# A change to a kernel

A Trainium2 kernel in raw Bass. Each change is traced through the code before it is run; then its result is given, and at the end why.

## The inputs

From the reference program:

~~~python
kernel_name = 'mk_audio_tower_d1_tok_audfeat512_r4_6cce78'
~~~

The reference program's inputs, by name, type and shape:

~~~text
x: float32 [64, 750, 128]
L0_tok_W: float32 [128, 2048]
L0_tok_b: float32 [128]
L0_attn_gamma: float32 [128]
L0_attn_beta: float32 [128]
L0_attn_wq1: float32 [512, 128]
L0_attn_wqd: float32 [512, 3]
L0_attn_wk1: float32 [512, 128]
L0_attn_wkd: float32 [512, 3]
L0_attn_wv1: float32 [512, 128]
L0_attn_wvd: float32 [512, 3]
L0_attn_wout: float32 [128, 512]
L0_ffn_gate_weight: float32 [16, 128]
L0_ffn_w1: float32 [16, 512, 128]
L0_ffn_w2: float32 [16, 128, 512]
~~~

## The kernel

This version passes the check below. Parts that the changes do not touch are left out, as marked.

~~~python
from contextlib import ExitStack
import concourse.bass as bass
from concourse import mybir
F32 = mybir.dt.float32
BF16 = mybir.dt.bfloat16
I32 = mybir.dt.int32
U32 = mybir.dt.uint32
ALU = mybir.AluOpType
ACT = mybir.ActivationFunctionType
AXX = mybir.AxisListType.X
B, T, D = 64, 750, 128
P, S = 16, 8
NT = 93
MR = NT + 1
H, DH = 8, 64
E, F = 16, 512
EPS = 1e-5
GB = 4
NG = B // GB
GT = GB * NT
QB = H * DH // 128
NBLK = 3 * QB
CAP = B * NT + 128
ROWS = E * CAP + 128
NTILE = (2 * B * NT + E * 127) // 128
FB = F // 128
ESTRIDE = 32
C_IOTA, C_BASE, C_TILE, C_BLK, C_REP, C_END = 0, E, 2 * E, 2 * E + 1, 2 * E + 1 + GB, 2 * E + 1 + GB + 128
def build(nc, x, w_tok, b_tok, gamma, beta, wq, wk, wv, cq, ck, cv, w_out, w_gate, w1, w2,
          c_ident, c_bias, c_tri, c_misc, out):
    rows = nc.dram_tensor("expert_rows", [ROWS, D], F32, kind="Internal").ap()
    ctx = ExitStack()
    with ctx:
        def sb(name, shape, dt=F32):
            return ctx.enter_context(nc.sbuf_tensor(name, shape, dt))
        def sem(name):
            return ctx.enter_context(nc.semaphore(name))
# ... lines 38 to 47 left out
        ident = sb("ident", [128, 128])
# ... lines 49 to 56 left out
        tokT = sb("tokT", [D, GT])
        resid = sb("resid", [NT, B * D])
        stat = sb("stat", [NT, GB, 6])
        mv = sb("mv", [NT, GB, 2])
        veps = sb("veps", [NT, GB])
        rstd = sb("rstd", [NT, GB])
        xn = sb("xn", [NT, GB, D])
# ... lines 64 to 69 left out
        prob = sb("prob", [NT, 2, 4, NT])
        probT = sb("probT", [NT, 2, 4, NT])
        rden = sb("rden", [NT, 2, 4])
        attn = sb("attn", [NT, H * DH])
        attnT = sb("attnT", [128, QB, NT])
        stat2 = sb("stat2", [NT, GB, 6])
        mv2 = sb("mv2", [NT, GB, 2])
        veps2 = sb("veps2", [NT, GB])
        rstd2 = sb("rstd2", [NT, GB])
        hn = [sb(f"hn{u}", [NT, GB, D]) for u in range(2)]
        hnT = sb("hnT", [D, GT])
# ... lines 81 to 87 left out
        egap = sb("egap", [NT, GB])
        wts = sb("wts", [NT, 2, GB])
        wden = sb("wden", [NT, GB])
# ... lines 91 to 103 left out
        NX, NO = 4, 4
# ... lines 105 to 122 left out
        ps = [ctx.enter_context(nc.psum_tensor(f"ps{i}", [128, 512], F32)) for i in range(3)]
        psTok, psP = ps[0], ps[1:3]
        psS = ctx.enter_context(nc.psum_tensor("psS", [128, 2, 512], F32))
        psO = ctx.enter_context(nc.psum_tensor("psO", [128, 2, 512], F32))
        psV = ctx.enter_context(nc.psum_tensor("psV", [128, 512], F32))
# ... lines 128 to 130 left out
        psHn = psO[:, 1, 0:GT]
# ... lines 132 to 141 left out
        tok_mm, tok_evac, tok_tr, res_evac = sem("tok_mm"), sem("tok_evac"), sem("tok_tr"), sem("res_evac")
        ln_stat, ln_mv, ln_veps, ln_rstd, xn_ready = (
            sem("ln_stat"), sem("ln_mv"), sem("ln_veps"), sem("ln_rstd"), sem("xn_ready"))
        xnT_tr, xnT_evac = sem("xnT_tr"), sem("xnT_evac")
        proj_mm, tap2_done, tap1_done, conv_done = (
            sem("proj_mm"), sem("tap2_done"), sem("tap1_done"), sem("conv_done"))
        v_tr, v_evac, s_mm, max_done, shift_done, exp_done = (
            sem("v_tr"), sem("v_evac"), sem("s_mm"), sem("max_done"), sem("shift_done"), sem("exp_done"))
        p_tr, p_evac, pv_mm, den_done, norm_done = (
            sem("p_tr"), sem("p_evac"), sem("pv_mm"), sem("den_done"), sem("norm_done"))
        a_tr, a_evac, out_mm, res_add = sem("a_tr"), sem("a_evac"), sem("out_mm"), sem("res_add")
        ln2_stat, ln2_mv, ln2_veps, ln2_rstd, hn_ready = (
            sem("ln2_stat"), sem("ln2_mv"), sem("ln2_veps"), sem("ln2_rstd"), sem("hn_ready"))
        hnT_tr, hnT_evac, gate_mm, logit_copy, top_done, topi_done, idxf_done = (
            sem("hnT_tr"), sem("hnT_evac"), sem("gate_mm"), sem("logit_copy"), sem("top_done"),
            sem("topi_done"), sem("idxf_done"))
        hot_done, mask_done, gap_done, egap_done, wden_done, w0_done, w1_done = (
            sem("hot_done"), sem("mask_done"), sem("gap_done"), sem("egap_done"), sem("wden_done"),
            sem("w0_done"), sem("w1_done"))
        rank_mm, pos_done, base_done, sel_done, slotf_done, slot_done, wsel_done, rw_done = (
            sem("rank_mm"), sem("pos_done"), sem("base_done"), sem("sel_done"), sem("slotf_done"), sem("slot_done"),
            sem("wsel_done"), sem("rw_done"))
        rwT_tr, rwT_evac = sem("rwT_tr"), sem("rwT_evac")
        scattered = sem("scattered")
        dve_step, tcol_ready, table_mm, table_ready, tail_ready, tails_out = (
            sem("dve_step"), sem("tcol_ready"), sem("table_mm"), sem("table_ready"), sem("tail_ready"), sem("tails_out"))
        xs_in = [sem(f"xs_in{k}") for k in range(NX)]
        xs_tr, xs_evac, up_mm, silu_done, sum_mm = (
            sem("xs_tr"), sem("xs_evac"), sem("up_mm"), sem("silu_done"), sem("sum_mm"))
        w_ready, tile_sum, part_tr, part_evac, mean_ready, down_mm, y_evac, y_rep, ymix_ready = (
# ... lines 172 to 176 left out
        def heads(psum, width):
            return psum[:NT, :, 0:4 * width].rearrange("p a (h c) -> p a h c", c=width)
        def wait(eng, s, value):
            if isinstance(value, int) and value <= 0:
                return
            eng.wait_ge(s, value)
        passed = sem("passed")
        def wait_apart(eng, s, value):
            wait(eng, s, value)
            if not isinstance(value, int):
                eng.sem_inc(passed, 1)
        class Stage:
            def __init__(self, on):
                self.tok, self.norm, self.proj, self.attn, self.gate, self.scat = on
                self.last = self.gate
        def stages(t):
            return Stage([0 <= t - k < NG for k in range(6)])
        FULL = Stage([True] * 6)
        LOOP_FROM, LOOP_PAIRS = 6, (NG - 6) // 2
        LAST_T = NG + 4
        def run(eng, step):
            for t in range(LOOP_FROM):
                step(t, t % 2, stages(t))
            with eng.Fori(0, LOOP_PAIRS) as r:
                for t in range(LOOP_FROM, LOOP_FROM + 2):
                    step(r * 2 + t, t % 2, FULL)
            for t in range(LOOP_FROM + 2 * LOOP_PAIRS, LAST_T + 1):
                step(t, t % 2, stages(t))
        PROJ = {(s, half_): (3 * s,) if half_ == 0 else (3 * s + 1, 3 * s + 2) for s in range(GB) for half_ in range(2)}
        def tails(eng, first):
            for e in range(first, E, 2):
                start = eng.value_load(taili[0:1, e:e + 1], min_val=0, max_val=E * CAP)
                eng.dma_start(rows[bass.ds(start, 128), :], zeros[:, :]).then_inc(tails_out, 16)
        block = ctx.enter_context(nc.Block())
        @block.sync
        def _(sp):
            sp.dma_start(xbuf[0][:].rearrange("p b r m -> p (b r m)"), x[:, bass.ds(0, GB * S * MR)]).then_inc(x_in[0], 16)
            sp.dma_start(xbuf[1][:].rearrange("p b r m -> p (b r m)"), x[:, bass.ds(GB * S * MR, GB * S * MR)]).then_inc(x_in[1], 16)
            for dst, src in ((wqkv[:, 0:QB, :], wq), (wqkv[:, QB:2 * QB, :], wk), (wqkv[:, 2 * QB:, :], wv),
                             (taps[:, 0:QB, :], cq), (taps[:, QB:2 * QB, :], ck), (taps[:, 2 * QB:, :], cv),
                             (wout[:, :, :], w_out), (wgate[:, :], w_gate)):
                sp.dma_start(dst, src).then_inc(proj_w_in, 16)
            with sp.Fori(0, (NG - 2) // 2) as r:
                for u in range(2):
                    sp.wait_ge(tok_mm, r * 2 + (u + 1))
                    sp.dma_start(xbuf[u][:].rearrange("p b r m -> p (b r m)"),
                                 x[:, bass.ds((r * 2 + (u + 2)) * (GB * S * MR), GB * S * MR)]).then_inc(x_in[u], 16)
            sp.wait_ge(tok_mm, NG)
            for u in range(2):
                sp.dma_start(w2s[2 + u], w2[:, 2 + u, :, :]).then_inc(late_w_in, 16)
            sp.wait_ge(zeros_ready, 1)
            sp.dma_start(rows[E * CAP:ROWS, :], zeros[:, :]).then_inc(zero_tile_out, 16)
            sp.wait_ge(tail_ready, 1)
            tails(sp, 0)
            sp.wait_ge(table_ready, 1)
            sp.wait_ge(scattered, 16 * 2 * B)
            sp.wait_ge(zero_tile_out, 16)
            sp.wait_ge(tails_out, 16 * E)
            def fetch(i, k):
                start = sp.value_load(tab[0:1, bass.ds(i, 1)], min_val=0, max_val=E * CAP)
                wait(sp, xs_tr, i - (NX - 1))
                sp.dma_start(xs[k][:, :], rows[bass.ds(start, 128), :]).then_inc(xs_in[k], 16)
            for k in range(NX):
                fetch(k, k)
# ... lines 241 to 243 left out
            with sp.Fori(0, NG // NO) as r:
                for u in range(NO):
                    sp.wait_ge(out_add, r * NO + (u + 1))
                    sp.dma_start(out[bass.ds((r * NO + u) * GB, GB), :, :].rearrange("b t d -> t b d"),
                                 osb[u][:, :].rearrange("t (b d) -> t b d", d=D)).then_inc(out_done[u], 16)
            for u in range(NO):
                sp.wait_ge(out_done[u], 16 * (NG // NO))
        @block.tensor
        def _(pe):
            pe.wait_ge(tok_w_in, 16)
            pe.wait_ge(small_in, 16 * 7)
            def tok_taps(t, u, first, count):
                if first == 0:
                    wait(pe, x_in[u], (t - u) * 8 + 16)
                    wait(pe, tok_evac, t)
                for p in range(first, first + count):
                    r, m = p % S, p // S
                    mm = nc.tensor.matmul(psTok[:, 0:GT], wtok[:, p, :], xbuf[u][:, :, r, m:m + NT],
                                          start=(p == 0), stop=(p == P - 1))
                if first + count == P:
                    mm.then_inc(tok_mm, 1)
            def proj(t, u, f, k):
                if k == 0:
                    wait(pe, xnT_evac, t - 1)
                    if isinstance(t, int) and t == 2:
                        pe.wait_ge(proj_w_in, 16 * 8)
                if k == 1 and f.norm:
                    wait(pe, res_evac, t)
                if k == 4 and f.norm:
                    wait(pe, xnT_evac, t)
                wait(pe, conv_done, (t - 2) * NBLK + (k - 1))
                nc.tensor.matmul(psP[(k + 1) % 2][:, 0:GT], wqkv[:, k, :], xnT[u][:, :], start=True,
                                 stop=True).then_inc(proj_mm, 1)
            def step(t, u, f):
                for s in range(GB):
                    n = (t - 3) * GB + s
                    prev = f.attn and s > 0 or f.last and s == 0
                    if prev:
                        pe.wait_ge(exp_done, n)
                        for a in range(2):
                            for hh in range(4):
# ... lines 285 to 287 left out
                    if f.attn:
                        if s == 0:
                            pe.wait_ge(conv_done, (t - 2) * NBLK)
                        wait(pe, a_evac, n - 1)
                        for j in range(QB):
                            mm = nc.tensor.transpose(psV[:NT, j * 128:(j + 1) * 128],
                                                     qkv[1 - u][:, 2 * QB + j, s, :], ident[:, :])
                        mm.then_inc(v_tr, 1)
                    if f.tok:
                        tok_taps(t, u, 4 * s, 2)
                    if f.attn:
                        if s == 0 and isinstance(t, int) and t == 3:
                            pe.wait_ge(bias_cast, 3)
                        wait(pe, p_evac, n * 2)
                        for a in range(2):
                            nc.tensor.matmul(psS[:NT, a, 0:4 * NT], ident16[:NT, :NT], bias[:, a, :],
# ... lines 304 to 311 left out
                    if prev:
                        pe.wait_ge(p_evac, n * 2)
                        pe.wait_ge(v_evac, n)
                        wait(pe, norm_done, n - 1)
                        wait(pe, res_add, n - 1)
                        if f.gate and s == 2:
                            wait(pe, hnT_evac, t - 3)
                        if f.gate and s == 3:
                            wait(pe, logit_copy, t - 3)
                        if f.scat and s == 0:
                            wait(pe, pos_done, t - 4)
                        for h in range(H):
                            mm = nc.tensor.matmul(psO[:NT, h // 4, (h % 4) * (DH + 1):(h % 4 + 1) * (DH + 1)],
                                                  probT[:, h % 2, h // 2, :], vrow[(s + 1) % 2][:, h, :],
                                                  start=True, stop=True)
                        mm.then_inc(pv_mm, 1)
                    if f.tok:
                        tok_taps(t, u, 4 * s + 2, 1)
                    if f.norm and s == 0:
                        wait(pe, tok_evac, t)
                        wait(pe, conv_done, (t - 2) * NBLK)
                        for b in range(GB):
                            mm = nc.tensor.transpose(psP[0][:NT, b * D:(b + 1) * D], tokT[:, b * NT:(b + 1) * NT],
                                                     ident[:, :])
                        mm.then_inc(tok_tr, 1)
                    if f.norm and s == 1:
                        wait(pe, xn_ready, t)
                        wait(pe, conv_done, (t - 2) * NBLK + 3)
                        for b in range(GB):
                            mm = nc.tensor.transpose(psP[1][:, b * NT:(b + 1) * NT], xn[:, b, :], ident[:NT, :NT])
                        mm.then_inc(xnT_tr, 1)
                    if f.proj:
                        for k in PROJ.get((s, 0), ()):
                            proj(t, u, f, k)
                    if f.attn and prev:
                        pe.wait_ge(v_evac, n + 1)
                    if f.scat and s == 0:
                        wait(pe, rw_done, t - 4)
                        wait(pe, a_evac, n - 1 if prev else B)
                        mm = nc.tensor.transpose(psRT, rw[:, :, :].rearrange("p b e -> p (b e)"),
                                                 ident[:NT, :NT])
                        if not prev:
                            mm.then_inc(rwT_tr, 1)
                    if prev:
                        pe.wait_ge(norm_done, n)
                        for j in range(QB):
                            mm = nc.tensor.transpose(psV[:, j * NT:(j + 1) * NT], attn[:, j * 128:(j + 1) * 128],
                                                     ident[:NT, :NT])
                        mm.then_inc(a_tr, 1)
                    if f.tok:
                        tok_taps(t, u, 4 * s + 3, 1)
                    if f.gate and s == 1:
                        wait(pe, hn_ready, t - 3)
                        for b in range(GB):
                            mm = nc.tensor.transpose(psHn[:, b * NT:(b + 1) * NT], hn[u][:, b, :],
                                                     ident[:NT, :NT])
                        mm.then_inc(hnT_tr, 1)
                    if f.gate and s == 2:
                        wait(pe, hnT_evac, t - 3)
                        for b in range(GB):
                            mm = nc.tensor.matmul(psGate[:, b * E:(b + 1) * E], hnT[:, b * NT:(b + 1) * NT],
                                                  wgate[:, :], start=True, stop=True)
                        mm.then_inc(gate_mm, 1)
# ... lines 375 to 379 left out
                            nc.tensor.matmul(psRank[:, (b + 1) * E:].rearrange("p (b e) -> p b e", e=E), ones16[:, :NT], later,
                                             start=False, stop=(b == GB - 2))
                        for b in range(GB):
                            mm = nc.tensor.matmul(psTot, ones16[:, :], mask[:, b * E:(b + 1) * E],
                                                  start=(b == 0), stop=(b == GB - 1))
                        mm.then_inc(rank_mm, 1)
                    if f.proj:
                        for k in PROJ.get((s, 1), ()):
                            proj(t, u, f, k)
                    if prev:
                        pe.wait_ge(a_evac, n)
                        if f.gate and s == 3:
                            wait(pe, base_done, t - 3)
                        for j in range(QB):
                            mm = nc.tensor.matmul(psWout, attnT[:, j, :], wout[:, j, :],
# ... lines 395 to 403 left out
            def turn(i, k, first=False):
                pe.wait_ge(xs_in[k], (i - k) * (16 // NX) + 16)
                if not first:
                    pe.wait_ge(xs_evac, i - 1)
                nc.tensor.transpose(psS[:, k % 2, 0:128], xs[k][:, :], ident[:, :]).then_inc(xs_tr, 1)
            def up(i, k, first=False):
                pe.wait_ge(w_ready, i + 1)
                pe.wait_ge(xs_evac, i + 1)
                if not first:
                    pe.wait_ge(silu_done, i - 1)
                for j in range(FB):
                    mm = nc.tensor.matmul(psO[:, k % 2, j * 128:(j + 1) * 128], wtile[k % 2][:, j * 128:(j + 1) * 128],
                                          xsT[k % 2][:, :], start=True, stop=True)
                mm.then_inc(up_mm, 1)
# ... lines 418 to 453 left out
            def mix(g, u):
                pe.wait_ge(rstage_done, g + 1)
                wait(pe, out_add, g - (NO - 1))
                nc.tensor.matmul(psOut[u], rstage[u][:, :], ymix[:, :, :].rearrange("p b d -> p (b d)"),
                                 start=True, stop=True).then_inc(mix_mm, 1)
# ... lines 459 to 464 left out
        def _(ac):
            ac.dma_start(wtok[:, :, :], w_tok).then_inc(tok_w_in, 16)
            for dst, src in ((btok[:, :], b_tok), (ident[:, :], c_ident), (gam[:, :], gamma), (bet[:, :], beta),
                             (bias32[:, :], c_bias), (tri32[:, :], c_tri), (misc[:, :], c_misc)):
                ac.dma_start(dst, src).then_inc(small_in, 16)
            ac.wait_ge(small_in, 16 * 7)
            def tap2(t, u, k):
                wait(ac, proj_mm, (t - 2) * NBLK + (k + 1))
                if k == 0 and isinstance(t, int) and t == 2:
                    ac.wait_ge(taps_ready, 1)
                nc.scalar.activation(qkv[u][:, k, :, :], psP[(k + 1) % 2][:, 0:GT].rearrange("p (b n) -> p b n", n=NT),
                                     ACT.Copy, scale=taps[:, k, 2:3]).then_inc(tap2_done, 1)
            def step(t, u, f):
                for s in range(GB):
                    n = (t - 3) * GB + s
                    prev = f.attn and s > 0 or f.last and s == 0
                    if prev:
                        wait(ac, pv_mm, n - 1)
                        for a in range(2):
                            ac.wait_ge(p_tr, n * 2 - 1 + a)
                            nc.scalar.activation(probT[:, a, :, :].rearrange("p h n -> p (h n)"),
                                                 psS[:NT, a, 0:4 * NT], ACT.Copy).then_inc(p_evac, 1)
                    if f.attn:
                        ac.wait_ge(v_tr, n + 1)
                        wait(ac, pv_mm, n - 1)
                        if isinstance(t, int) and t == 3 and s == 0:
                            ac.wait_ge(vones_ready, 2)
                        nc.scalar.activation(vrow[s % 2][:, :, 0:DH],
                                             psV[:NT, :].rearrange("p (h d) -> p h d", d=DH), ACT.Copy)\
                            .then_inc(v_evac, 1)
                    if f.norm and s == 0:
                        wait(ac, tok_tr, t)
                        nc.scalar.activation(resid[:, bass.ds((t - 1) * (GB * D), GB * D)], psP[0][:NT, :],
                                             ACT.Copy).then_inc(res_evac, 1)
                    if f.norm and s == 1:
                        wait(ac, xnT_tr, t)
                        nc.scalar.activation(xnT[1 - u][:, :], psP[1][:, 0:GT], ACT.Identity, bias=bet[:, 0:1],
                                             scale=gam[:, 0:1]).then_inc(xnT_evac, 1)
                    if f.proj:
                        for k in PROJ.get((s, 0), ()):
                            tap2(t, u, k)
                    if f.scat and s == 0:
                        if prev:
                            ac.wait_ge(a_tr, n)
                        else:
                            ac.wait_ge(rwT_tr, 1)
                        nc.scalar.activation(rwT[:, bass.ds((t - 5) * NT, NT)], psRT, ACT.Copy).then_inc(rwT_evac, 1)
                    if prev:
                        ac.wait_ge(a_tr, n)
                        wait(ac, out_mm, n - 1)
                        nc.scalar.activation(attnT[:, :, :].rearrange("p j n -> p (j n)"), psV[:, 0:GT],
                                             ACT.Copy).then_inc(a_evac, 1)
                    if f.attn:
                        ac.wait_ge(shift_done, n + 1)
                        flat = prob[:, :, :, :].rearrange("p a h n -> p (a h n)")
                        nc.scalar.activation(flat, flat, ACT.Exp).then_inc(exp_done, 1)
                    if f.gate and s == 1:
                        wait(ac, hnT_tr, t - 3)
                        nc.scalar.activation(hnT[:, :], psHn, ACT.Copy).then_inc(hnT_evac, 1)
                    if f.gate and s == 2:
                        wait(ac, gap_done, t - 3)
                        nc.scalar.activation(egap[:, :], gap[:, :], ACT.Exp).then_inc(egap_done, 1)
                    if f.proj:
                        for k in PROJ.get((s, 1), ()):
                            tap2(t, u, k)
                    if f.tok and s == GB - 1:
                        wait(ac, tok_mm, t + 1)
                        wait(ac, tok_tr, t)
                        nc.scalar.activation(tokT[:, :], psTok[:, 0:GT], ACT.Identity,
                                             bias=btok[:, 0:1]).then_inc(tok_evac, 1)
            run(ac, step)
            ac.wait_ge(tail_ready, 1)
            tails(ac, 1)
            def silu(i, k, first=False):
                ac.wait_ge(up_mm, i + 1)
                if not first:
                    ac.wait_ge(tile_sum, i - 1)
                nc.scalar.activation(act[k][:, :], psO[:, k, :], ACT.Silu).then_inc(silu_done, 1)
            def xs_copy(i, k, first=False):
                ac.wait_ge(xs_tr, i + 1)
                if not first:
                    ac.wait_ge(up_mm, i - 1)
                nc.scalar.activation(xsT[k][:, :], psS[:, k, 0:128], ACT.Copy).then_inc(xs_evac, 1)
            xs_copy(0, 0, True)
            xs_copy(1, 1, True)
# ... lines 550 to 559 left out
            def stage(g, u):
                wait(ac, mix_mm, g - (NO - 1))
                nc.scalar.activation(rstage[u][:, :], rwT[:, bass.ds(g * NT, NT)], ACT.Copy).then_inc(rstage_done, 1)
# ... lines 563 to 569 left out
        def _(dve):
# ... lines 571 to 577 left out
            nc.vector.tensor_scalar(taps[:, 0:QB, :], taps[:, 0:QB, :], float(DH) ** -0.5, None,
                                    ALU.mult).then_inc(taps_ready, 1)
            dve.wait_ge(taps_ready, 1)
            dve.wait_ge(rwzero_ready, 1)
            dve.wait_ge(consts_ready, 1)
            def conv(t, u, k):
                src = psP[(k + 1) % 2][:, 0:GT].rearrange("p (b n) -> p b n", n=NT)
                dst = qkv[u][:, k, :, :]
                wait(dve, tap2_done, (t - 2) * NBLK + (k + 1))
                nc.vector.scalar_tensor_tensor(dst[:, :, 1:NT], src[:, :, 0:NT - 1], taps[:, k, 1:2], dst[:, :, 1:NT],
                                               ALU.mult, ALU.add).then_inc(tap1_done, 1)
                wait(dve, tap1_done, (t - 2) * NBLK + (k + 1))
                nc.vector.scalar_tensor_tensor(dst[:, :, 2:NT], src[:, :, 0:NT - 2], taps[:, k, 0:1], dst[:, :, 2:NT],
                                               ALU.mult, ALU.add).then_inc(conv_done, 1)
            def norm(g, src, stat, mv, dst, s_stat, s_mv, s_rstd, rstd, s_done):
                for b in range(GB):
                    i = nc.vector.bn_stats(stat[:, b, :], src(b))
                i.then_inc(s_stat, 1)
                wait_apart(dve, s_stat, g + 1)
                for b in range(GB):
                    i = nc.vector.bn_aggr(mv[:, b, :], stat[:, b, :])
                i.then_inc(s_mv, 1)
                wait(dve, s_rstd, g + 1)
                for b in range(GB):
                    i = nc.vector.tensor_scalar(dst[:, b, :], src(b), mv[:, b, 0:1], rstd[:, b:b + 1],
                                                ALU.subtract, ALU.mult)
                i.then_inc(s_done, 1)
            def step(t, u, f):
                for s in range(GB):
                    n = (t - 3) * GB + s
                    prev = f.attn and s > 0 or f.last and s == 0
                    if f.attn:
                        dve.wait_ge(s_mm, n + 1)
                        nc.vector.tensor_reduce(rmax[:, :, :], heads(psS, NT), AXX, ALU.max).then_inc(max_done, 1)
                        dve.wait_ge(max_done, n + 1)
                        wait(dve, p_tr, n * 2)
                        nc.vector.tensor_tensor(prob[:, :, :, :], heads(psS, NT),
                                                rmax[:, :, :].unsqueeze(3).broadcast_to([NT, 2, 4, NT]),
                                                ALU.subtract).then_inc(shift_done, 1)
                    if prev:
                        o = heads(psO, DH + 1)
                        dve.wait_ge(pv_mm, n)
                        nc.vector.reciprocal(rden[:, :, :], o[:, :, :, DH]).then_inc(den_done, 1)
                        dve.wait_ge(den_done, n)
                        wait(dve, a_tr, n - 1)
                        nc.vector.tensor_tensor(attn[:, :].rearrange("p (a h d) -> p a h d", a=2, d=DH),
                                                o[:, :, :, 0:DH],
                                                rden[:, :, :].unsqueeze(3).broadcast_to([NT, 2, 4, DH]),
                                                ALU.mult).then_inc(norm_done, 1)
                    if f.norm and s == 0:
                        wait(dve, res_evac, t)
                        norm(t - 1, lambda b: resid[:, bass.ds((t - 1) * (GB * D) + b * D, D)], stat, mv, xn,
                             ln_stat, ln_mv, ln_rstd, rstd, xn_ready)
                    if f.gate and s == 1:
                        wait(dve, res_add, (t - 3) * GB)
                        wait(dve, scattered, (t - 5) * (16 * 2 * GB))
                        norm(t - 4, lambda b: resid[:, bass.ds((t - 4) * (GB * D) + b * D, D)], stat2, mv2, hn[u],
                             ln2_stat, ln2_mv, ln2_rstd, rstd2, hn_ready)
                    if f.gate and s == 2:
                        route(t - 4)
                    if f.gate and s == 3:
                        place(t - 4, u)
                    if f.proj:
                        for half_ in range(2):
                            for k in PROJ.get((s, half_), ()):
                                conv(t, u, k)
                    if prev:
                        dve.wait_ge(out_mm, n)
                        res = resid[:, bass.ds((n - 1) * D, D)]
                        nc.vector.tensor_tensor(res, psWout, res, ALU.add).then_inc(res_add, 1)
            def route(g):
                wait(dve, gate_mm, g + 1)
                nc.vector.tensor_copy(logit[:, :, :].rearrange("p b e -> p (b e)"), psGate).then_inc(logit_copy, 1)
                wait_apart(dve, logit_copy, g + 1)
                for b in range(GB):
                    i = nc.vector.max(top[:, b, :], logit[:, b, :])
                i.then_inc(top_done, 1)
                wait_apart(dve, top_done, g + 1)
                for b in range(GB):
                    i = nc.vector.max_index(topi[:, b, :], top[:, b, :], logit[:, b, :])
                i.then_inc(topi_done, 1)
                nc.vector.tensor_tensor(gap[:, :], top[:, :, 1], top[:, :, 0], ALU.subtract).then_inc(gap_done, 1)
                wait(dve, topi_done, g + 1)
                nc.vector.tensor_copy(idxf[:, :, :], topi[:, :, 0:2].rearrange("p b k -> p k b")).then_inc(idxf_done, 1)
                wait(dve, idxf_done, g + 1)
                nc.vector.tensor_tensor(hot[:, :, :], iota.unsqueeze(1).broadcast_to([NT, 2 * GB, E]),
                                        idxf[:, :, :].rearrange("p k b -> p (k b)").unsqueeze(2)
                                        .broadcast_to([NT, 2 * GB, E]), ALU.is_equal).then_inc(hot_done, 1)
                wait(dve, hot_done, g + 1)
                nc.vector.tensor_tensor(mask[:, :].rearrange("p (b e) -> p b e", e=E), hot[:, 0:GB, :],
                                        hot[:, GB:, :], ALU.add).then_inc(mask_done, 1)
            def place(g, u):
                wait(dve, egap_done, g + 1)
                nc.vector.tensor_scalar(wden[:, :], egap[:, :], 1.0, None, ALU.add).then_inc(wden_done, 1)
                wait(dve, rank_mm, g + 1)
                was = base[u]
                nc.vector.tensor_tensor(pos[:, :].rearrange("p (b e) -> p b e", e=E),
                                        psRank.rearrange("p (b e) -> p b e", e=E),
                                        was[:NT, :].unsqueeze(1).broadcast_to([NT, GB, E]), ALU.add)\
                    .then_inc(pos_done, 1)
                nc.vector.tensor_tensor(base[1 - u][:, :], was[:, :], psTot, ALU.add).then_inc(base_done, 1)
                wait(dve, wden_done, g + 1)
                nc.vector.reciprocal(wts[:, 0, :], wden[:, :]).then_inc(w0_done, 1)
                wait(dve, pos_done, g + 1)
                nc.vector.tensor_tensor(sel[:, :, :].rearrange("p (k b) e -> p k (b e)", k=2),
                                        hot[:, :, :].rearrange("p (k b) e -> p k (b e)", k=2),
                                        pos[:, :].unsqueeze(1).broadcast_to([NT, 2, GB * E]), ALU.mult)\
                    .then_inc(sel_done, 1)
                wait(dve, w0_done, g + 1)
                nc.vector.tensor_tensor(wts[:, 1, :], egap[:, :], wts[:, 0, :], ALU.mult).then_inc(w1_done, 1)
                wait(dve, sel_done, g + 1)
                nc.vector.tensor_reduce(slotf[:, :], sel[:, :, :], AXX, ALU.add).then_inc(slotf_done, 1)
                wait(dve, w1_done, g + 1)
                nc.vector.tensor_tensor(wsel[:, :, :], hot[:, :, :],
                                        wts[:, :, :].rearrange("p k b -> p (k b)").unsqueeze(2)
                                        .broadcast_to([NT, 2 * GB, E]), ALU.mult).then_inc(wsel_done, 1)
                wait(dve, slotf_done, g + 1)
                nc.vector.tensor_copy(slot[u][:, :], slotf[:, :]).then_inc(slot_done, 1)
                wait(dve, wsel_done, g + 1)
                wait(dve, rwT_evac, g)
                nc.vector.tensor_tensor(rw[:, :, 0:E], wsel[:, 0:GB, :], wsel[:, GB:, :], ALU.add).then_inc(rw_done, 1)
                wait(dve, base_done, g + 1)
            run(dve, step)
            steps = [0]
            def link(ins):
                steps[0] += 1
                ins.then_inc(dve_step, 1)
                dve.wait_ge(dve_step, steps[0])
# ... lines 706 to 730 left out
            def tile_total(i, k):
                wait_apart(dve, silu_done, i + 1)
                nc.vector.tensor_reduce(part[:, bass.ds(i, 1), :].rearrange("p i j -> p (i j)"),
                                        act[k][:, :].rearrange("p (j n) -> p j n", n=128), AXX, ALU.add)\
                    .then_inc(tile_sum, 1)
# ... lines 736 to 750 left out
            def finish(g, u, first=False):
                dve.wait_ge(mix_mm, g + 1)
                if not first:
                    dve.wait_ge(out_done[u], (g - u) * (16 // NO))
                nc.vector.tensor_tensor(osb[u][:, :], psOut[u], resid[:, bass.ds(g * (GB * D), GB * D)],
                                        ALU.add).then_inc(out_add, 1)
# ... lines 757 to 762 left out
        def _(pool):
            pool.wait_ge(small_in, 16 * 7)
            nc.gpsimd.tensor_copy(bias[:, :, :].rearrange("p a n -> p (a n)"), bias32[:, :]).then_inc(bias_cast, 1)
            nc.gpsimd.tensor_copy(ident16[:, :], ident[:, :]).then_inc(bias_cast, 1)
            nc.gpsimd.tensor_copy(tri[:, :], tri32[:, :]).then_inc(bias_cast, 1)
            nc.gpsimd.memset(ones16[:, :], 1.0).then_inc(bias_cast, 1)
# ... lines 769 to 772 left out
            def step(t, u, f):
                if f.norm:
                    wait_apart(pool, ln_mv, t)
                    nc.gpsimd.tensor_scalar(veps[:, :], mv[:, :, 1], 1.0 + EPS, EPS * EPS, ALU.mult, ALU.add)\
                        .then_inc(ln_veps, 1)
                    wait(pool, ln_veps, t)
                    nc.gpsimd.tensor_tensor(rstd[:, :], veps[:, :], half[:, :], ALU.pow).then_inc(ln_rstd, 1)
                if f.gate:
                    wait_apart(pool, ln2_mv, t - 3)
                    nc.gpsimd.tensor_scalar(veps2[:, :], mv2[:, :, 1], 1.0, EPS, ALU.mult, ALU.add)\
                        .then_inc(ln2_veps, 1)
                    wait(pool, ln2_veps, t - 3)
                    nc.gpsimd.tensor_tensor(rstd2[:, :], veps2[:, :], half[:, :], ALU.pow).then_inc(ln2_rstd, 1)
                if f.scat:
                    scatter(t - 5, u)
            def scatter(g, u):
                wait_apart(pool, slot_done, g + 1)
                for k in range(2):
                    for b in range(GB):
                        c = k * GB + b
                        nc.gpsimd.indirect_dma_start(
                            rows, bass.IndirectOffsetOnAxis(slot[1 - u][:, c:c + 1], 0), hn[1 - u][:, b, :], None)\
                            .then_inc(scattered, 16)
            run(pool, step)
            def expert(i, k):
                at = pool.value_load(tab[0:1, bass.ds(i + 128, 1)], min_val=0, max_val=(E - 1) * F)
                if not isinstance(i, int):
                    wait_apart(pool, up_mm, i - 1)
                nc.gpsimd.tensor_copy(wtile[k][:, :], w1s[:, bass.ds(at, F)]).then_inc(w_ready, 1)
            pool.wait_ge(table_ready, 1)
            pool.wait_ge(expert_w_in, 32)
# ... lines 804 to 809 left out
def kernel(**inputs):
# ... lines 811 to 816 left out
    def w(name):
        return np.asarray(inputs[name])
    def blocks(a):
        return a.T.reshape(D, QB, 128)
    def tapcols(a):
        return a.reshape(QB, 128, 3).transpose(1, 0, 2)
# ... lines 823 to 849 left out
    for name, a in data.items():
        a = np.ascontiguousarray(a)
        arrays[f"in_{name}"] = a
        args.append(nc.dram_tensor(f"in_{name}", a.shape, mybir.dt.from_np(a.dtype), kind="ExternalInput").ap())
    args.append(nc.dram_tensor("out_0", (B, NT, D), F32, kind="ExternalOutput").ap())
# ... lines 855 to 858 left out
~~~

## The check

Each version is built for the chip and then run in the instruction-level simulator with its race detector on. The run must end, and the outputs must be finite and agree with the reference within bounds. A version can fail by a data race, a semaphore race, a deadlock, NaN or inf, wrong values, a read of memory that it has not written, or a refusal by the build. The simulator fills memory that was never written with NaN and refuses most reads of bytes that still belong to an earlier tile.

## Change 1, to the kernel above

~~~diff
--- before.py
+++ after.py
@@ -162,7 +162,7 @@
             sem("rank_mm"), sem("pos_done"), sem("base_done"), sem("sel_done"), sem("slotf_done"), sem("slot_done"),
             sem("wsel_done"), sem("rw_done"))
         rwT_tr, rwT_evac = sem("rwT_tr"), sem("rwT_evac")
-        scattered = sem("scattered")
+        scattered = [sem(f"scattered{u}") for u in range(2)]
         dve_step, tcol_ready, table_mm, table_ready, tail_ready, tails_out = (
             sem("dve_step"), sem("tcol_ready"), sem("table_mm"), sem("table_ready"), sem("tail_ready"), sem("tails_out"))
         xs_in = [sem(f"xs_in{k}") for k in range(NX)]
@@ -202,7 +202,6 @@
                     step(r * 2 + t, t % 2, FULL)
             for t in range(LOOP_FROM + 2 * LOOP_PAIRS, LAST_T + 1):
                 step(t, t % 2, stages(t))
-        PROJ = {(s, half_): (3 * s,) if half_ == 0 else (3 * s + 1, 3 * s + 2) for s in range(GB) for half_ in range(2)}
         def tails(eng, first):
             for e in range(first, E, 2):
                 start = eng.value_load(taili[0:1, e:e + 1], min_val=0, max_val=E * CAP)
@@ -229,7 +228,8 @@
             sp.wait_ge(tail_ready, 1)
             tails(sp, 0)
             sp.wait_ge(table_ready, 1)
-            sp.wait_ge(scattered, 16 * 2 * B)
+            for u in range(2):
+                sp.wait_ge(scattered[u], 16 * B)
             sp.wait_ge(zero_tile_out, 16)
             sp.wait_ge(tails_out, 16 * E)
             def fetch(i, k):
@@ -293,8 +293,30 @@
                             mm = nc.tensor.transpose(psV[:NT, j * 128:(j + 1) * 128],
                                                      qkv[1 - u][:, 2 * QB + j, s, :], ident[:, :])
                         mm.then_inc(v_tr, 1)
+                    if f.proj:
+                        proj(t, u, f, 3 * s)
+                    if f.norm and s == 0:
+                        wait(pe, tok_evac, t)
+                        wait(pe, conv_done, (t - 2) * NBLK)
+                        for b in range(GB):
+                            mm = nc.tensor.transpose(psP[0][:NT, b * D:(b + 1) * D], tokT[:, b * NT:(b + 1) * NT],
+                                                     ident[:, :])
+                        mm.then_inc(tok_tr, 1)
+                    if f.norm and s == 1:
+                        wait(pe, xn_ready, t)
+                        wait(pe, conv_done, (t - 2) * NBLK + 3)
+                        for b in range(GB):
+                            mm = nc.tensor.transpose(psP[1][:, b * NT:(b + 1) * NT], xn[:, b, :], ident[:NT, :NT])
+                        mm.then_inc(xnT_tr, 1)
+                    if f.gate and s == 2:
+                        wait(pe, hn_ready, t - 3)
+                        wait(pe, norm_done, n - 1 if f.attn else B)
+                        for b in range(GB):
+                            mm = nc.tensor.transpose(psHn[:, b * NT:(b + 1) * NT], hn[u][:, b, :],
+                                                     ident[:NT, :NT])
+                        mm.then_inc(hnT_tr, 1)
                     if f.tok:
-                        tok_taps(t, u, 4 * s, 2)
+                        tok_taps(t, u, 4 * s, 1)
                     if f.attn:
                         if s == 0 and isinstance(t, int) and t == 3:
                             pe.wait_ge(bias_cast, 3)
@@ -325,24 +347,10 @@
                                                   probT[:, h % 2, h // 2, :], vrow[(s + 1) % 2][:, h, :],
                                                   start=True, stop=True)
                         mm.then_inc(pv_mm, 1)
+                    if f.proj:
+                        proj(t, u, f, 3 * s + 1)
                     if f.tok:
-                        tok_taps(t, u, 4 * s + 2, 1)
-                    if f.norm and s == 0:
-                        wait(pe, tok_evac, t)
-                        wait(pe, conv_done, (t - 2) * NBLK)
-                        for b in range(GB):
-                            mm = nc.tensor.transpose(psP[0][:NT, b * D:(b + 1) * D], tokT[:, b * NT:(b + 1) * NT],
-                                                     ident[:, :])
-                        mm.then_inc(tok_tr, 1)
-                    if f.norm and s == 1:
-                        wait(pe, xn_ready, t)
-                        wait(pe, conv_done, (t - 2) * NBLK + 3)
-                        for b in range(GB):
-                            mm = nc.tensor.transpose(psP[1][:, b * NT:(b + 1) * NT], xn[:, b, :], ident[:NT, :NT])
-                        mm.then_inc(xnT_tr, 1)
-                    if f.proj:
-                        for k in PROJ.get((s, 0), ()):
-                            proj(t, u, f, k)
+                        tok_taps(t, u, 4 * s + 1, 2)
                     if f.attn and prev:
                         pe.wait_ge(v_evac, n + 1)
                     if f.scat and s == 0:
@@ -358,14 +366,6 @@
                             mm = nc.tensor.transpose(psV[:, j * NT:(j + 1) * NT], attn[:, j * 128:(j + 1) * 128],
                                                      ident[:NT, :NT])
                         mm.then_inc(a_tr, 1)
-                    if f.tok:
-                        tok_taps(t, u, 4 * s + 3, 1)
-                    if f.gate and s == 1:
-                        wait(pe, hn_ready, t - 3)
-                        for b in range(GB):
-                            mm = nc.tensor.transpose(psHn[:, b * NT:(b + 1) * NT], hn[u][:, b, :],
-                                                     ident[:NT, :NT])
-                        mm.then_inc(hnT_tr, 1)
                     if f.gate and s == 2:
                         wait(pe, hnT_evac, t - 3)
                         for b in range(GB):
@@ -383,9 +383,10 @@
                             mm = nc.tensor.matmul(psTot, ones16[:, :], mask[:, b * E:(b + 1) * E],
                                                   start=(b == 0), stop=(b == GB - 1))
                         mm.then_inc(rank_mm, 1)
+                    if f.tok:
+                        tok_taps(t, u, 4 * s + 3, 1)
                     if f.proj:
-                        for k in PROJ.get((s, 1), ()):
-                            proj(t, u, f, k)
+                        proj(t, u, f, 3 * s + 2)
                     if prev:
                         pe.wait_ge(a_evac, n)
                         if f.gate and s == 3:
@@ -492,6 +493,8 @@
                         nc.scalar.activation(vrow[s % 2][:, :, 0:DH],
                                              psV[:NT, :].rearrange("p (h d) -> p h d", d=DH), ACT.Copy)\
                             .then_inc(v_evac, 1)
+                    if f.proj:
+                        tap2(t, u, 3 * s)
                     if f.norm and s == 0:
                         wait(ac, tok_tr, t)
                         nc.scalar.activation(resid[:, bass.ds((t - 1) * (GB * D), GB * D)], psP[0][:NT, :],
@@ -500,9 +503,15 @@
                         wait(ac, xnT_tr, t)
                         nc.scalar.activation(xnT[1 - u][:, :], psP[1][:, 0:GT], ACT.Identity, bias=bet[:, 0:1],
                                              scale=gam[:, 0:1]).then_inc(xnT_evac, 1)
+                    if f.gate and s == 2:
+                        wait(ac, hnT_tr, t - 3)
+                        nc.scalar.activation(hnT[:, :], psHn, ACT.Copy).then_inc(hnT_evac, 1)
                     if f.proj:
-                        for k in PROJ.get((s, 0), ()):
-                            tap2(t, u, k)
+                        tap2(t, u, 3 * s + 1)
+                    if f.attn:
+                        ac.wait_ge(shift_done, n + 1)
+                        flat = prob[:, :, :, :].rearrange("p a h n -> p (a h n)")
+                        nc.scalar.activation(flat, flat, ACT.Exp).then_inc(exp_done, 1)
                     if f.scat and s == 0:
                         if prev:
                             ac.wait_ge(a_tr, n)
@@ -514,19 +523,11 @@
                         wait(ac, out_mm, n - 1)
                         nc.scalar.activation(attnT[:, :, :].rearrange("p j n -> p (j n)"), psV[:, 0:GT],
                                              ACT.Copy).then_inc(a_evac, 1)
-                    if f.attn:
-                        ac.wait_ge(shift_done, n + 1)
-                        flat = prob[:, :, :, :].rearrange("p a h n -> p (a h n)")
-                        nc.scalar.activation(flat, flat, ACT.Exp).then_inc(exp_done, 1)
-                    if f.gate and s == 1:
-                        wait(ac, hnT_tr, t - 3)
-                        nc.scalar.activation(hnT[:, :], psHn, ACT.Copy).then_inc(hnT_evac, 1)
-                    if f.gate and s == 2:
+                    if f.gate and s == 3:
                         wait(ac, gap_done, t - 3)
                         nc.scalar.activation(egap[:, :], gap[:, :], ACT.Exp).then_inc(egap_done, 1)
                     if f.proj:
-                        for k in PROJ.get((s, 1), ()):
-                            tap2(t, u, k)
+                        tap2(t, u, 3 * s + 2)
                     if f.tok and s == GB - 1:
                         wait(ac, tok_mm, t + 1)
                         wait(ac, tok_tr, t)
@@ -589,23 +590,33 @@
                 wait(dve, tap1_done, (t - 2) * NBLK + (k + 1))
                 nc.vector.scalar_tensor_tensor(dst[:, :, 2:NT], src[:, :, 0:NT - 2], taps[:, k, 0:1], dst[:, :, 2:NT],
                                                ALU.mult, ALU.add).then_inc(conv_done, 1)
-            def norm(g, src, stat, mv, dst, s_stat, s_mv, s_rstd, rstd, s_done):
+            def stats(g, stat, mv, s_stat, s_mv):
                 for b in range(GB):
-                    i = nc.vector.bn_stats(stat[:, b, :], src(b))
+                    i = nc.vector.bn_stats(stat[:, b, :], resid[:, bass.ds(g * (GB * D) + b * D, D)])
                 i.then_inc(s_stat, 1)
                 wait_apart(dve, s_stat, g + 1)
                 for b in range(GB):
                     i = nc.vector.bn_aggr(mv[:, b, :], stat[:, b, :])
                 i.then_inc(s_mv, 1)
+            def normalise(g, mv, rstd, dst, s_rstd, s_done):
                 wait(dve, s_rstd, g + 1)
                 for b in range(GB):
-                    i = nc.vector.tensor_scalar(dst[:, b, :], src(b), mv[:, b, 0:1], rstd[:, b:b + 1],
-                                                ALU.subtract, ALU.mult)
+                    i = nc.vector.tensor_scalar(dst[:, b, :], resid[:, bass.ds(g * (GB * D) + b * D, D)],
+                                                mv[:, b, 0:1], rstd[:, b:b + 1], ALU.subtract, ALU.mult)
                 i.then_inc(s_done, 1)
             def step(t, u, f):
                 for s in range(GB):
                     n = (t - 3) * GB + s
                     prev = f.attn and s > 0 or f.last and s == 0
+                    if f.proj:
+                        conv(t, u, 3 * s)
+                    if f.scat and s == 0:
+                        place(t - 5, 1 - u)
+                    if f.gate and s == 1:
+                        wait(dve, res_add, (t - 3) * GB)
+                        stats(t - 4, stat2, mv2, ln2_stat, ln2_mv)
+                    if f.gate and s == 3:
+                        choose(t - 4)
                     if f.attn:
                         dve.wait_ge(s_mm, n + 1)
                         nc.vector.tensor_reduce(rmax[:, :, :], heads(psS, NT), AXX, ALU.max).then_inc(max_done, 1)
@@ -626,21 +637,20 @@
                                                 ALU.mult).then_inc(norm_done, 1)
                     if f.norm and s == 0:
                         wait(dve, res_evac, t)
-                        norm(t - 1, lambda b: resid[:, bass.ds((t - 1) * (GB * D) + b * D, D)], stat, mv, xn,
-                             ln_stat, ln_mv, ln_rstd, rstd, xn_ready)
+                        stats(t - 1, stat, mv, ln_stat, ln_mv)
+                    if f.proj:
+                        conv(t, u, 3 * s + 1)
                     if f.gate and s == 1:
-                        wait(dve, res_add, (t - 3) * GB)
-                        wait(dve, scattered, (t - 5) * (16 * 2 * GB))
-                        norm(t - 4, lambda b: resid[:, bass.ds((t - 4) * (GB * D) + b * D, D)], stat2, mv2, hn[u],
-                             ln2_stat, ln2_mv, ln2_rstd, rstd2, hn_ready)
+                        wait(dve, scattered[u], (t - u - 4) * (16 * GB))
+                        normalise(t - 4, mv2, rstd2, hn[u], ln2_rstd, hn_ready)
+                    if f.gate and s == 3:
+                        rank(t - 4, u)
+                    if f.proj:
+                        conv(t, u, 3 * s + 2)
+                    if f.norm and s == 0:
+                        normalise(t - 1, mv, rstd, xn, ln_rstd, xn_ready)
                     if f.gate and s == 2:
                         route(t - 4)
-                    if f.gate and s == 3:
-                        place(t - 4, u)
-                    if f.proj:
-                        for half_ in range(2):
-                            for k in PROJ.get((s, half_), ()):
-                                conv(t, u, k)
                     if prev:
                         dve.wait_ge(out_mm, n)
                         res = resid[:, bass.ds((n - 1) * D, D)]
@@ -657,6 +667,7 @@
                     i = nc.vector.max_index(topi[:, b, :], top[:, b, :], logit[:, b, :])
                 i.then_inc(topi_done, 1)
                 nc.vector.tensor_tensor(gap[:, :], top[:, :, 1], top[:, :, 0], ALU.subtract).then_inc(gap_done, 1)
+            def choose(g):
                 wait(dve, topi_done, g + 1)
                 nc.vector.tensor_copy(idxf[:, :, :], topi[:, :, 0:2].rearrange("p b k -> p k b")).then_inc(idxf_done, 1)
                 wait(dve, idxf_done, g + 1)
@@ -666,9 +677,7 @@
                 wait(dve, hot_done, g + 1)
                 nc.vector.tensor_tensor(mask[:, :].rearrange("p (b e) -> p b e", e=E), hot[:, 0:GB, :],
                                         hot[:, GB:, :], ALU.add).then_inc(mask_done, 1)
-            def place(g, u):
-                wait(dve, egap_done, g + 1)
-                nc.vector.tensor_scalar(wden[:, :], egap[:, :], 1.0, None, ALU.add).then_inc(wden_done, 1)
+            def rank(g, u):
                 wait(dve, rank_mm, g + 1)
                 was = base[u]
                 nc.vector.tensor_tensor(pos[:, :].rearrange("p (b e) -> p b e", e=E),
@@ -676,6 +685,9 @@
                                         was[:NT, :].unsqueeze(1).broadcast_to([NT, GB, E]), ALU.add)\
                     .then_inc(pos_done, 1)
                 nc.vector.tensor_tensor(base[1 - u][:, :], was[:, :], psTot, ALU.add).then_inc(base_done, 1)
+            def place(g, u):
+                wait(dve, egap_done, g + 1)
+                nc.vector.tensor_scalar(wden[:, :], egap[:, :], 1.0, None, ALU.add).then_inc(wden_done, 1)
                 wait(dve, wden_done, g + 1)
                 nc.vector.reciprocal(wts[:, 0, :], wden[:, :]).then_inc(w0_done, 1)
                 wait(dve, pos_done, g + 1)
@@ -792,7 +804,7 @@
                         c = k * GB + b
                         nc.gpsimd.indirect_dma_start(
                             rows, bass.IndirectOffsetOnAxis(slot[1 - u][:, c:c + 1], 0), hn[1 - u][:, b, :], None)\
-                            .then_inc(scattered, 16)
+                            .then_inc(scattered[1 - u], 16)
             run(pool, step)
             def expert(i, k):
                 at = pool.value_load(tab[0:1, bass.ds(i + 128, 1)], min_val=0, max_val=(E - 1) * F)
~~~

### Trace

1. Hunks in order.
 - `scattered` becomes two semaphores; SP waits on each for `16 * B`.
 - `PROJ` goes away; all engines now use k = 3s, 3s+1, 3s+2 directly.
 - PE: proj 3s and the tokT, xn and hn transposes move before the taps. hn goes from s=1 to s=2 and gains a `norm_done` wait. Taps become 1+2+1. Banks: psP[0], psP[1], psO bank 1 (psHn), psTok.
 - ACT: tap2 is spread out, hnT moves to s=2, exp moves before attnT, egap moves to s=3.
 - DVE: `norm` splits into `stats` and `normalise`; `route` into `route` and `choose`; `place` into `rank` and `place`. `place` runs one step later, at s=0, with `1 - u`.
 - Pool: scatter increments `scattered[1 - u]`.

2. Stage ranges: NG = 16, so norm is t=1..16, proj 2..17, attn 3..18, gate 4..19, scat 5..20, and LAST_T = 20. NBLK = 12 and s = 0..3 gives k = 0..11 once each, ascending on PE, ACT and DVE, so the `proj_mm`, `tap2_done` and `conv_done` counts keep their meaning. Taps per s are 4s, 4s+1, 4s+2, 4s+3: sixteen in total, p=15 last.

3. Can psP[0] be overwritten early at s=0? Proj 0 writes psP[1] and needs conv_done (t-2)*12-1, which covers the previous k=10, the last user of psP[1]. The tokT transposes write psP[0] after `wait(pe, conv_done, (t - 2) * NBLK)`, so k=11 has been read. Proj 1 (psP[0]) is held by `wait(pe, res_evac, t)`. Proj 2 (psP[1]) needs +1, which is conv 0. These are closed by those waits.

4. s=1: proj 3 takes psP[0] after +2 (conv 1). The xn transposes take psP[1] after +3 (conv 2) and xn_ready t. Proj 4 also takes psP[1], and `k == 4` waits xnT_evac t. At t=1 there is no proj, so proj 0 of t=2 must protect psP[1]; its `wait(pe, xnT_evac, t - 1)` does. While ACT reads one psP bank, the conv on DVE reads the other or follows `tap2_done`.

5. Does moving tap2(0) early trample qkv[u], which attention of step t-1 reads? Proj 0 of step t follows those matmuls on PE. The Trainium skill's TensorE page states that matmuls start and complete in program order, so `proj_mm` covers the earlier reads.

6. psHn is columns 0:372 of psO bank 1, which the pv results also use. At s=2 the last pv gave pv_mm n-1, and DVE's reads of it end with norm_done n-1, exactly the new wait. Example: t=6, s=2, n=14, wait 13. At t=19 attn is off and the wait is B = 64, the final value. The following pv at s=2 waits hnT_evac t-3, so ACT's read is safe. Placement of psGate, psRank, psTot and psRT is left out. The printed guards remain: pv at s=3 waits logit_copy, pv at s=0 waits pos_done t-4, and out_mm at s=3 waits base_done.

7. Split scatter semaphores. One group is 8 DMAs of 16, which is 128. Step T with parity v waits for (T-v-4)*64. T=4 and 5 give 0. T=6 gives 128, group 0 in hn[0], scattered at step 5 with `scattered[1 - u]` = index 0. T=7 gives 128 on index 1, group 1. T=18 gives 14*64 = 896, seven groups. The next scatter on that index needs the hn about to be written, so no later DMA can fill the count. The DMA page's warning about two DMAs sharing a semaphore is met, since each wait is for everything issued on that index. Final total per index is 8*128 = 1024 = 16*64.

8. slot: place(t-5, 1-u) writes slot[1-u], and scatter(t-5, u) reads slot[1-u] and hn[1-u], a match. The previous reader of that slot is group t-7. Step t-1 waited on `scattered[1-u]` through group (t-1)-6 = t-7 before its normalise, so DVE has already seen it.

9. The delayed `place`: does anything it reads get overwritten first?
 - egap is rewritten by ACT at s=3 of t after gap_done t-3, which DVE's route raises at s=2, after place waited wden_done and w1_done.
 - hot and pos are rewritten at s=3, after sel_done and wsel_done.
 - gap and top are rewritten at s=2, after place saw egap_done.
 - topi is rewritten after idxf_done.
 - base: rank of t follows place's base_done wait, and rank keeps parity u.
 - rw: the wait on rwT_evac g covers PE's previous read.
 
 At t=20, place(15, 0) runs because scat is on.

10. stats and normalise: mv and rstd have separate copies for each norm. normalise waits rstd, which Pool makes after ln_mv, so mv is complete. xn is rewritten after res_evac t, which ACT issues after its xnT_evac t-1, itself behind xnT_tr. At s=1, stats waits res_add (t-3)*4, reached at the end of s=0 on DVE.

11. Is there a cycle at s=0? DVE conv 0 needs tap2(0), behind ACT's p_evac and v_evac, which need PE instructions ahead of or just before proj 0. place then needs egap_done and rank's results from step t-1. The max needs s_mm, before which PE waits only p_evac, tok_evac and earlier work. pv follows; res_evac frees proj 1. ACT's exp now sits behind tap2(1), needing proj 1, which does not need exp n+1. attn gives norm_done; rw_done is already raised; a_tr then releases ACT's rwT and attnT, tap2(2), and DVE's conv 2. normalise needs only Pool, whose previous scatter waited on a place already run.

12. s=1 and s=2: proj 4 needs xnT_evac, which precedes tap2(4) on ACT. The hn transposes need normalise from s=1, and hnT_evac precedes tap2(7), so pv and then proj 7 are reached. At s=3, choose runs before the max using s=2's topi; rank follows conv 10. PE's rank group follows proj 10 and a_tr; its own leading lines are left out. egap waits gap from s=2; tap2(11) follows the late tap. No wait points back.

13. Operands: every moved instruction keeps its engine, memories and shapes. `stats` and `normalise` index resid with g as the lambdas did. One more semaphore is small growth; no buffer grows.

14. The riskiest new access is PE writing psHn at s=2 before that subblock's pv, closed by `wait(pe, norm_done, n - 1 if f.attn else B)` and the following hnT_evac wait. Next is the slot overwrite, closed by the wait on `scattered` one step earlier. No fault found on the printed lines; the forecast is a pass, with residual doubt from the hidden PSUM aliases.

Verdict before the run: it passes the check (chance of passing: 87 in 100).

### Result

The version passed the check.

## Why change 1 passed

A near version failed with a semaphore race:

~~~text
SemaphoreRace: DVE (I-4796) waits for semaphore $173 scattered >= 128, which can be met by Pool (I-5905) (incremented it to 16), Pool (I-5908) (incremented it to 32), Pool (I-5911) (incremented it to 48), Pool (I-5914) (incremented it to 64), Pool (I-5917) (incremented it to 80), Pool (I-5920) (incremented it to 96), Pool (I-5923) (incremented it to 112), Pool (I-5926) (incremented it to 128) and also by Pool (I-5954) (incremented it to 144), Pool (I-5957) (incremented it to 160), Pool (I-5960) (incremented it to 176), Pool (I-5963) (incremented it to 192), Pool (I-5966) (incremented it to 208), Pool (I-5969) (incremented it to 224), Pool (I-5972) (incremented it to 240), Pool (I-5975) (incr [cut]
~~~

From that version to this one:

~~~diff
--- before.py
+++ after.py
@@ -163,5 +163,5 @@
             sem("wsel_done"), sem("rw_done"))
         rwT_tr, rwT_evac = sem("rwT_tr"), sem("rwT_evac")
-        scattered = sem("scattered")
+        scattered = [sem(f"scattered{u}") for u in range(2)]
         dve_step, tcol_ready, table_mm, table_ready, tail_ready, tails_out = (
             sem("dve_step"), sem("tcol_ready"), sem("table_mm"), sem("table_ready"), sem("tail_ready"), sem("tails_out"))
@@ -229,5 +229,6 @@
             tails(sp, 0)
             sp.wait_ge(table_ready, 1)
-            sp.wait_ge(scattered, 16 * 2 * B)
+            for u in range(2):
+                sp.wait_ge(scattered[u], 16 * B)
             sp.wait_ge(zero_tile_out, 16)
             sp.wait_ge(tails_out, 16 * E)
@@ -641,5 +642,5 @@
                         conv(t, u, 3 * s + 1)
                     if f.gate and s == 1:
-                        wait(dve, scattered, (t - 5) * (16 * 2 * GB))
+                        wait(dve, scattered[u], (t - u - 4) * (16 * GB))
                         normalise(t - 4, mv2, rstd2, hn[u], ln2_rstd, hn_ready)
                     if f.gate and s == 3:
@@ -804,5 +805,5 @@
                         nc.gpsimd.indirect_dma_start(
                             rows, bass.IndirectOffsetOnAxis(slot[1 - u][:, c:c + 1], 0), hn[1 - u][:, b, :], None)\
-                            .then_inc(scattered, 16)
+                            .then_inc(scattered[1 - u], 16)
             run(pool, step)
             def expert(i, k):
~~~

The easiest place to break was reuse of `hn[u]`, which scatter DMAs may still be reading. In the kernel before the change, DVE's `step` took `wait(dve, scattered, ...)` before it called `norm`, whose `bn_aggr` raised `ln2_mv`. Pool's `wait_apart(pool, ln2_mv, t - 3)` therefore held back `scatter(t - 5, u)` until DVE had passed the wait.

The change splits `norm`: `stats` now raises `ln2_mv` before the scatter wait, and `place(t - 5, 1 - u)` has already raised `slot_done`. Pool can then issue group t-5 while DVE waits for groups up to t-6. The near version's message shows this: `scattered >= 128` can be met by 16 to 128 and also by 144 onward. Those are likely groups 0 and 1 at t = 6, eight DMAs of 16 each.

Here group g increments `scattered[g % 2]`, through `scattered[1 - u]`. DVE's `wait(dve, scattered[u], (t - u - 4) * (16 * GB))` counts every DMA issued so far on that index. The next one, group t-4, needs `slot_done` from `place` one step later, behind this wait on DVE.

The rule is in the message: a wait must not be one that can also be met by an increment it did not count, unless that increment is ordered after the wait or after the increments it counted. The DMA page gives the same ground: DMAs sharing a semaphore can fill each other's count.

The trace in hindsight. The forecast was right. Step 7 decided it: indices alternate, T=6 and T=7 each wait 128, T=18 waits 896, and 8 × 128 = 1024 = `16 * B`. It did not say that moving `ln2_mv` ahead of the wait is what made one semaphore unsafe.

Step 9 has a false number: "At t=20, place(15, 0) runs". With u = 0 the call is `place(t - 5, 1 - u)`, that is `place(15, 1)`, which writes `slot[1]`, as `scatter(15, 0)` reads. Its conclusion stands.

Steps 6, 12 and 14 leaned on left-out lines: the PSUM aliases and the start of the rank group. The simulator pass settles that doubt for the check, not for a chip.

To carry over. When a phase is split so that a signal is raised before a DMA-completion wait, check whether that signal held back later DMAs on the same semaphore; if so, each wait must count every increment of its semaphore that is ordered neither after the wait nor after the increments it counts.
